# Second adjacency sweep: alternating PSUM accumulators and output buffers by group parity, loop unrolled by two, four whole-precision blocks per group

A Trainium2 kernel in raw Bass, reviewed for correctness before it was run.

## The reference

~~~python
import numpy as np
import jax
import jax.numpy as jnp
def _softmax(x, axis=-1):
    return jax.nn.softmax(x, axis=axis)
def _gelu(x):
    return jax.nn.gelu(x, approximate=True)
def _silu(x):
    return jax.nn.silu(x)
def _sigmoid(x):
    return jax.nn.sigmoid(x)
def _layernorm(x, axis=-1, eps=1e-05):
    m = jnp.mean(x, axis=axis, keepdims=True)
    v = jnp.var(x, axis=axis, keepdims=True)
    return (x - m) / jnp.sqrt(v + eps)
def _scatter_add(tgt, idx, src, axis=0):
    return tgt.at[idx].add(src)
def _segment_sum(src, seg, n):
    return jax.ops.segment_sum(src, seg, n)
kernel_name = 'mk_adj_preln_d2_adj_r2_643c5d'
def setup_inputs(seed: int=0):
    np.random.seed(seed)
    _w = jnp.asarray
    def _rec_inputs():
        import jax
        import jax.numpy as jnp
        _gk = jax.random.key(seed)
        x = -0.000929 + 1 * jax.random.normal(jax.random.fold_in(_gk, 1), (4096, 128), jnp.float32)
        _w = (1.0 + jnp.arange(4096, dtype=jnp.float32)) ** (-0.5)
        _w = _w / _w.mean()
        _pij = jnp.clip(0.00195312 * _w[:, None] * _w[None, :], 0.0, 1.0)
        _a = jax.random.uniform(jax.random.fold_in(_gk, 2), (4096, 4096)) < _pij
        _a = jnp.logical_or(_a, jnp.eye(4096, dtype=bool))
        _af = _a.astype(jnp.float32)
        _af = _af * jax.random.uniform(jax.random.fold_in(_gk, 3), (4096, 4096), jnp.float32, 0.05, 1)
        adj = _af
        return (x, adj)
    x, adj = _rec_inputs()
    def _L0_gnn_setup():
        import jax, jax.numpy as jnp
        import numpy as np
        N, E, D = (4096, 4096, 128)
        key = jax.random.key(seed)
        k1, k2 = jax.random.split(key)
        X = jax.random.normal(k1, (N, D), dtype=jnp.float32)
        H = jax.random.uniform(k2, (N, E), dtype=jnp.float32)
        return {'X': X, 'H': H}
    _L0_gnn_all = _L0_gnn_setup()
    _L0_gnn_in = {k: v for k, v in _L0_gnn_all.items() if k in ()}
    del _L0_gnn_all
    def _L1_gnn_setup():
        import jax, jax.numpy as jnp
        import numpy as np
        N = 8192
        U = 128
        AVG_DEGREE = 32
        key = jax.random.key(seed)
        kx, ka, kw = jax.random.split(key, 3)
        x = jax.random.normal(kx, (N, U), dtype=jnp.float32)
        adj = (jax.random.uniform(ka, (N, N)) < AVG_DEGREE / N).astype(jnp.float32)
        W = jax.random.normal(kw, (U, U), dtype=jnp.float32) * 0.05
        b = jnp.zeros((U,), dtype=jnp.float32)
        return {'x': x, 'adj': adj, 'W': W, 'b': b}
    _L1_gnn_all = _L1_gnn_setup()
    _L1_gnn_in = {k: v for k, v in _L1_gnn_all.items() if k in ('W', 'b')}
    del _L1_gnn_all
    return {'x': x, 'adj': adj, 'L1_gnn_W': _L1_gnn_in['W'], 'L1_gnn_b': _L1_gnn_in['b']}
def reference(x, adj, L1_gnn_W, L1_gnn_b):
    import jax
    import jax.numpy as jnp
    def _L0_gnn_ref(X, H):
        import jax, jax.numpy as jnp
        import numpy as np
        N, E, D = (4096, 4096, 128)
        msg = jnp.matmul(H.T, X)
        inv_deg = 1.0 / H.sum(axis=0)
        inv_deg = jnp.where(jnp.isinf(inv_deg), 0.0, inv_deg)
        return msg * inv_deg[:, None]
    def _L1_gnn_ref(x, adj, W, b):
        import jax, jax.numpy as jnp
        import numpy as np
        N = 8192
        U = 128
        AVG_DEGREE = 32
        adj = jax.lax.stop_gradient(adj)
        neigh1 = adj @ x
        x1 = jax.nn.swish(neigh1 @ W + b)
        neigh2 = adj @ x1
        x2 = jax.nn.swish(neigh2 @ W + b)
        return x2
    h = jnp.maximum(_layernorm(x, axis=-1), 0.0)
    x = x + _L0_gnn_ref(h, adj)
    h = jnp.maximum(_layernorm(x, axis=-1), 0.0)
    x = x + _L1_gnn_ref(h, adj, L1_gnn_W, L1_gnn_b)
    return x
_drawn_inputs = setup_inputs
def setup_inputs(seed=0):
    import zlib
    import numpy as np
    out = dict(_drawn_inputs(seed))
    spreads = {'L1_gnn_b': (0.0, 0.1)}
    factors = {}
    for name, (base, spread) in spreads.items():
        noise = np.random.default_rng([zlib.crc32(name.encode()), seed]).standard_normal(out[name].shape)
        drawn = base * np.exp(spread * noise) if base else spread * noise
        out[name] = jnp.asarray(drawn.astype(out[name].dtype))
    for name, factor in factors.items():
        out[name] = (out[name] * factor).astype(out[name].dtype)
    return out
~~~

## The kernel before

This version passed the check below.

~~~python
import concourse.bass as bass
from concourse import mybir
from contextlib import ExitStack
P = 128
N = 4096
NT = N // P
EPS = 1e-5
FLT_MAX = 3.4028234663852886e38
SLAB = 256
SC = SLAB // P
RG = 8
NG = NT // RG
NS = N // SLAB
ITEMS = NS * NG
UNITS = 2
UT = RG // UNITS
RAW = 3
TRING = 6
LAG = 5
BODY = 12
TURNS = (ITEMS - NG) // BODY
POOL_UNITS = {(0, 1), (2, 1)}
HC = 2
GT = 4
N3G = NT // GT
SB = 32
QUARTERS = 4
QC = N // QUARTERS
BC = QC // (P // SB)
UC = 2
W3 = NT // UC
WQ = W3 // QUARTERS
TURNED3 = 8
RING3 = 4
GROUP = GT * P
EARLY3 = 2
WHOLE3 = (3, 8, 13)
POOL_ROWS = 384
def build(nc, x_in, adj, w_in, b_in, out):
    f32, f32r = mybir.dt.float32, mybir.dt.float32r
    ALU, ACT, AX = mybir.AluOpType, mybir.ActivationFunctionType, mybir.AxisListType
    x_tiles = x_in.rearrange("(t p) d -> p t d", p=P)
    out_tiles = out.rearrange("(t p) d -> p t d", p=P)
    adj_tiles = adj.rearrange("(t p) c -> p t c", p=P)
    adj_blocks = adj.rearrange("(t p) c -> p t c", p=SB)
    ctx = ExitStack()
    with ctx:
        def sb(name, shape, dt=f32, into=ctx):
            return into.enter_context(nc.sbuf_tensor(name, shape, dt))
        def ps(name, shape):
            return ctx.enter_context(nc.psum_tensor(name, shape, f32))
        def sem(name):
            return ctx.enter_context(nc.semaphore(name))
        x = sb("x", [P, NT, P])
        f_hi = sb("f_hi", [P, NT, P], f32r)
        f_lo = sb("f_lo", [P, NT, P], f32r)
        n1T = sb("n1T", [P, N])
        ident = sb("ident", [P, P])
        w = sb("w", [P, P])
        bias = sb("bias", [P, P])
        h2_hi = sb("h2_hi", [P, SC, P], f32r)
        h2_lo = sb("h2_lo", [P, SC, P], f32r)
        msgT = sb("msgT", [P, SLAB])
        u = sb("u", [P, 2, HC, P])
        degp = sb("degp", [P, BODY // NG, SC, NG])
        deg = sb("deg", [P, 5, SC])
        stats = sb("stats", [P, RG, 6])
        mv = sb("mv", [P, HC, 2])
        norm = sb("norm", [P, 4, HC])
        consts = sb("consts", [P, 3])
        mv0 = msgT[:, 0:2 * NT].rearrange("p (t two) -> p t two", two=2)
        norm0 = msgT[:, 2 * NT:6 * NT].rearrange("p (n t) -> p n t", n=4)
        h_rows = n1T[:, :].rearrange("p (t d) -> p t d", d=P)
        UNIT = RG * P
        sweep1, sweep2 = ExitStack(), ExitStack()
        at_hi = sb("at_hi", [P, TRING * SC, UNIT], f32r, into=sweep1)
        at_lo = sb("at_lo", [P, TRING * SC, UNIT], f32r, into=sweep1)
        raw = sb("raw", [P, RAW, RG, SLAB], into=sweep1)
        a_hi = sb("a_hi", [P, UNITS, UT, SLAB], f32r, into=sweep1)
        a_lo = sb("a_lo", [P, UNITS, UT, SLAB], f32r, into=sweep1)
        sweep1.close()
        raw3 = {n: sb(f"raw3_{n}", [P, GROUP // SB, BC], into=sweep2) for n in (2, 3)}
        at3_hi = sb("at3_hi", [P, RING3, UC, GROUP], f32r, into=sweep2)
        turned = {n: sb(f"turned{n}", [P, UC, GROUP], into=sweep2) for n in range(2, TURNED3)}
        tail = sb("tail", [P, 2, GROUP], into=sweep2)
        spare = sb("spare", [P, UNIT], into=sweep2)
        at3_lo = sb("at3_lo", [P, RING3, UC, GROUP], f32r, into=sweep2)
        for n in (0, 1):
            raw3[n] = sb(f"raw3_{n}", [P, GROUP // SB, BC], into=sweep2)
        for n in (0, 1):
            turned[n] = sb(f"turned{n}", [P, UC, GROUP], into=sweep2)
        sweep2.close()
        t_ps = ps("t_ps", [P, 2, RG * P])
        p1_ps = ps("p1_ps", [P, 512])
        m_ps = ps("m_ps", [P, 512])
        p2_ps = ps("p2_ps", [P, 2, 512])
        x_loaded = [sem(f"x_loaded{n}") for n in range(4)]
        bias_loaded = sem("bias_loaded")
        consts_ready = sem("consts_ready")
        pool_const = sem("pool_const")
        raw_loaded = [sem(f"raw_loaded{n}") for n in range(RAW)]
        a_hi_ready = sem("a_hi_ready")
        a_lo_dve = sem("a_lo_dve")
        a_lo_pool = sem("a_lo_pool")
        p1_done = sem("p1_done")
        t_done = sem("t_done")
        at_hi_ready = sem("at_hi_ready")
        at_lo_ready = sem("at_lo_ready")
        p2_done = sem("p2_done")
        n1_summed = sem("n1_summed")
        msgT_copied = sem("msgT_copied")
        msg_turned = sem("msg_turned")
        norm_ready = sem("norm_ready")
        u_ready = sem("u_ready")
        mv_ready = sem("mv_ready")
        pool_step = sem("pool_step")
        h_hi_ready = sem("h_hi_ready")
        h_ready = sem("h_ready")
        n1_zeroed = sem("n1_zeroed")
        h2_ready = sem("h2_ready")
        dve_step = sem("dve_step")
        act_step = sem("act_step")
        xw_done = sem("xw_done")
        z_ready = sem("z_ready")
        silu_done = sem("silu_done")
        x1_ready = sem("x1_ready")
        raw3_loaded = [sem(f"raw3_loaded{n}") for n in range(QUARTERS)]
        t3_done = sem("t3_done")
        at3_hi_ready = sem("at3_hi_ready")
        at3_lo_dve = sem("at3_lo_dve")
        at3_lo_pool = sem("at3_lo_pool")
        m3_done = sem("m3_done")
        n2_copied = sem("n2_copied")
        y_ready = sem("y_ready")
        w_in_y_out = sem("w_in_y_out")
        block = ctx.enter_context(nc.Block())
        def per_item(i, j, rate, extra=0):
            return i * (BODY * rate) + (rate * j + extra)
        def slab_of(i, j):
            return i * (BODY // NG) + j // NG
        def lo_count(i, j, last_u, pool):
            def mine(g, n):
                return ((g, n) in POOL_UNITS) == pool
            per_slab = sum(mine(g, n) for g in range(NG) for n in range(UNITS))
            here = sum(mine(g, n) for g in range(NG) for n in range(UNITS)
                       if (g, n) <= (j % NG, last_u))
            return i * (per_slab * (BODY // NG)) + (per_slab * (j // NG) + here)
        def wait(eng, s, value):
            if not (isinstance(value, int) and value <= 0):
                eng.wait_ge(s, value)
        def wait_lo(eng, i, j, n):
            if (j % NG, n) in POOL_UNITS:
                eng.wait_ge(a_lo_pool, lo_count(i, j, n, True))
            else:
                eng.wait_ge(a_lo_dve, lo_count(i, j, n, False))
        def first_sweep(eng, item):
            for j in range(NG):
                item(0, j)
            with eng.Fori(0, TURNS) as i:
                for j in range(NG, NG + BODY):
                    item(i, j)
        def split_count(g, j):
            return g * (W3 - len(WHOLE3)) + sum(n <= j and n not in WHOLE3 for n in range(W3))
        def turned_free(eng, g, j):
            if isinstance(g, int) and g * W3 + j < TURNED3:
                return
            back = (j - TURNED3) % W3
            if back in WHOLE3:
                eng.wait_ge(m3_done, g * W3 + (j - TURNED3 + 1))
            else:
                used = split_count(g, j - TURNED3) if j >= TURNED3 else split_count(g - 1, back)
                eng.wait_ge(at3_lo_dve, used)
                eng.wait_ge(at3_lo_pool, used)
        def lo3_part(eng, g, j, rows, done):
            eng.wait_ge(at3_hi_ready, split_count(g, j))
            eng.tensor_tensor(at3_lo[:, j % RING3, :, rows], turned[j % TURNED3][:, :, rows],
                              at3_hi[:, j % RING3, :, rows].bitcast(f32), ALU.subtract).then_inc(done, 1)
        def second_sweep(eng, group):
            group(0, True, False)
            with eng.Fori(1, N3G - 1) as g:
                group(g, False, False)
            group(N3G - 1, False, True)
        def a_lo_unit(eng, i, j, n, done):
            eng.wait_ge(a_hi_ready, per_item(i, j, UNITS, n + 1))
            src = raw[:, j % RAW, n * UT:(n + 1) * UT, :]
            eng.tensor_tensor(a_lo[:, n], src, a_hi[:, n].bitcast(f32), ALU.subtract).then_inc(done, 1)
        @block.sync
        def _(sp):
            def load(i, j):
                if j >= RAW:
                    sp.wait_ge(p1_done, per_item(i, j - RAW, UNITS, UNITS))
                g = j % NG
                sp.dma_start(raw[:, j % RAW],
                             adj_tiles[:, g * RG:(g + 1) * RG, bass.ds(slab_of(i, j) * SLAB, SLAB)])\
                  .then_inc(raw_loaded[j % RAW], 16)
            for j in range(NG):
                rows = slice(j * RG, (j + 1) * RG)
                sp.dma_start(x[:, rows], x_tiles[:, rows]).then_inc(x_loaded[j], 16)
                if j < RAW:
                    load(0, j)
            load(0, RAW)
            with sp.Fori(0, TURNS) as i:
                for j in range(NG, NG + BODY):
                    load(i, j)
            def group(g, first, last):
                for q in range(QUARTERS):
                    if first:
                        sp.wait_ge(*[(p1_done, ITEMS * UNITS), (p1_done, ITEMS * UNITS),
                                     (p2_done, 61 + 3), (p2_done, 63 + 3)][q])
                    else:
                        sp.wait_ge(t3_done, g * W3 + WQ * (q + 1 - QUARTERS))
                    for b in range(P // SB):
                        sp.dma_start(raw3[q][b * SB:(b + 1) * SB],
                                     adj_blocks[:, bass.ds(g * (GROUP // SB), GROUP // SB),
                                                q * QC + b * BC:q * QC + (b + 1) * BC])\
                          .then_inc(raw3_loaded[q], 16)
            second_sweep(sp, group)
        @block.tensor
        def _(pe):
            def three(out_ap, hi_w, lo_w, hi_m, lo_m, start, stop):
                pe.matmul(out_ap, hi_w, hi_m, start=start, stop=False)
                pe.matmul(out_ap, hi_w, lo_m, start=False, stop=False)
                return pe.matmul(out_ap, lo_w, hi_m, start=False, stop=stop)
            def transposes(i, j):
                pe.wait_ge(raw_loaded[j % RAW], i * (16 * BODY // RAW) + 16 * (j // RAW + 1))
                for c in range(SC):
                    if j > 0:
                        pe.wait_ge(at_lo_ready, per_item(i, j, SC, SC + c - 1))
                    for t in range(RG):
                        mm = pe.transpose(t_ps[:, c, t * P:(t + 1) * P],
                                          raw[:, j % RAW, t, c * P:(c + 1) * P], ident[:, :])
                    mm.then_inc(t_done, 1)
            def turn_message(i, j):
                pe.wait_ge(msgT_copied, slab_of(i, j))
                for c in range(SC):
                    mm = pe.transpose(m_ps[:, c * P:(c + 1) * P], msgT[:, c * P:(c + 1) * P], ident[:, :])
                mm.then_inc(msg_turned, 1)
            def p1(i, j):
                if j % NG == 0:
                    wait(pe, msgT_copied, slab_of(i, j))
                for n in range(UNITS):
                    if j < NG and isinstance(i, int):
                        pe.wait_ge(h_ready, j * UNITS + n + 1)
                    pe.wait_ge(a_hi_ready, per_item(i, j, UNITS, n + 1))
                    wait_lo(pe, i, j, n)
                    for t in range(UT):
                        r = (j % NG) * RG + n * UT + t
                        mm = three(p1_ps[:, 0:SLAB], f_hi[:, r], f_lo[:, r], a_hi[:, n, t], a_lo[:, n, t],
                                   r == 0, r == NT - 1)
                    mm.then_inc(p1_done, 1)
            def p2(i, j, run, dst=p2_ps, back=1):
                pe.wait_ge(h2_ready, slab_of(i, j) + 2)
                pe.wait_ge(at_lo_ready, per_item(i, j, SC, 2 * SC))
                pe.wait_ge(n1_summed, run + 2 - back)
                halves = dst if dst is p2_ps else dst.rearrange("p (h n) -> p h n", h=2)
                for half in range(2):
                    cols = slice(half * 512, (half + 1) * 512)
                    for c in range(SC):
                        slot = (j % TRING) * SC + c
                        mm = three(halves[:, half], h2_hi[:, c], h2_lo[:, c],
                                   at_hi[:, slot, cols], at_lo[:, slot, cols], c == 0, c == SC - 1)
                mm.then_inc(p2_done, 1)
            pe.wait_ge(consts_ready, 1)
            for j in range(NG):
                transposes(0, j)
                p1(0, j)
            with pe.Fori(0, TURNS) as i:
                for j in range(NG, NG + BODY):
                    transposes(i, j)
                    if j % NG == 0:
                        turn_message(i, j)
                    p1(i, j)
                    p2(i, j - LAG, per_item(i, j, 1, -NG))
            def features_w(dst, nodes, done):
                for t in range(GT):
                    mm = pe.matmul(dst[:, t * P:(t + 1) * P], nodes(t), w[:, :], start=True, stop=True)
                mm.then_inc(done, 1)
            def xw(e):
                pe.wait_ge(n1_summed, ITEMS - 1 + e // 2)
                wait(pe, z_ready, e - 1)
                features_w([p1_ps, m_ps][e % 2], lambda t: n1T[:, (e * GT + t) * P:(e * GT + t + 1) * P], xw_done)
            def m3(g, j, first):
                if first:
                    pe.wait_ge(x1_ready, j // 2 + 1)
                if j == 0 and not first:
                    pe.wait_ge(n2_copied, g)
                acc, start, stop = p2_ps[:, 0, :], j == 0, j == W3 - 1
                if j in WHOLE3:
                    pe.wait_ge(t3_done, g * W3 + (j + 1))
                    for c in range(UC):
                        mm = pe.matmul(acc, n1T[:, (UC * j + c) * P:(UC * j + c + 1) * P],
                                       turned[j % TURNED3][:, c], start=False, stop=False)
                else:
                    pe.wait_ge(at3_hi_ready, split_count(g, j))
                    for c in range(UC):
                        pe.matmul(acc, f_hi[:, UC * j + c], at3_hi[:, j % RING3, c],
                                  start=start and c == 0, stop=False)
                        pe.matmul(acc, f_lo[:, UC * j + c], at3_hi[:, j % RING3, c], start=False, stop=False)
                    pe.wait_ge(at3_lo_dve, split_count(g, j))
                    pe.wait_ge(at3_lo_pool, split_count(g, j))
                    for c in range(UC):
                        mm = pe.matmul(acc, f_hi[:, UC * j + c], at3_lo[:, j % RING3, c],
                                       start=False, stop=stop and c == UC - 1)
                mm.then_inc(m3_done, 1)
            def xw3(g):
                pe.wait_ge(n2_copied, g + 1)
                pe.wait_ge(z_ready, g + 8)
                features_w(p1_ps, lambda t: tail[:, 0, t * P:(t + 1) * P], xw_done)
            pe.wait_ge(w_in_y_out, 16)
            turn_message(0, ITEMS)
            p2(0, ITEMS - LAG, ITEMS - NG)
            pe.wait_ge(at_lo_ready, (ITEMS + 1) * SC)
            for g in range(NG):
                p2(0, ITEMS - NG + g, ITEMS - NG + 1 + g, dst=[t_ps[:, 0, :], p2_ps][g % 2], back=2)
                if g >= 1:
                    xw(2 * g - 2)
                    xw(2 * g - 1)
            xw(6)
            xw(7)
            def group(g, first, last):
                for j in range(W3):
                    m3(g, j, first)
                    if j == 2 and not first:
                        xw3(g - 1)
            second_sweep(pe, group)
            xw3(N3G - 1)
        @block.scalar
        def _(act):
            act.dma_start(w[:, :], w_in).then_inc(w_in_y_out, 16)
            act.dma_start(bias[:, :], b_in.rearrange("(a d) -> a d", a=1).to_broadcast([P, P])).then_inc(bias_loaded, 16)
            def relu(src, dst, hi, scale_shift):
                for t in range(HC):
                    for to in (dst,) if hi is None else (dst, hi):
                        ins = act.activation(to[:, t], src[:, t], ACT.Relu, bias=scale_shift[:, 3, t:t + 1],
                                             scale=scale_shift[:, 2, t:t + 1])
                ins.then_inc(u_ready, 1)
            def head(n):
                act.wait_ge(norm_ready, n * HC // RG + 1)
                tiles = slice(n * HC, (n + 1) * HC)
                relu(x[:, tiles], h_rows[:, tiles], None, norm0[:, :, tiles])
            def item(i, j):
                act.wait_ge(raw_loaded[j % RAW], i * (16 * BODY // RAW) + 16 * (j // RAW + 1))
                for n in range(UNITS):
                    wait(act, p1_done, per_item(i, j, UNITS, n + 1 - UNITS))
                    act.activation(a_hi[:, n], raw[:, j % RAW, n * UT:(n + 1) * UT, :], ACT.Copy)\
                       .then_inc(a_hi_ready, 1)
                if j % NG == 1 and j > NG:
                    slab_relu(slab_of(i, j), per_item(i, j - 1, 1, -NG + 2))
                if j == 0:
                    for n in range(RG // HC):
                        head(n)
                if j >= NG:
                    act.wait_ge(p2_done, per_item(i, j, 1, -NG + 1))
                for c in range(SC):
                    act.wait_ge(t_done, per_item(i, j, SC, c + 1))
                    act.activation(at_hi[:, (j % TRING) * SC + c, :], t_ps[:, c, :], ACT.Copy,
                                   accum_out=degp[:, (j // NG) % (BODY // NG), c, j % NG:j % NG + 1])\
                       .then_inc(at_hi_ready, 1)
                if j < NG - 1:
                    for n in range((j + 1) * RG // HC, (j + 2) * RG // HC):
                        head(n)
                if j % NG == NG - 1:
                    act.wait_ge(p1_done, per_item(i, j, UNITS, UNITS))
                    wait(act, msg_turned, slab_of(i, j))
                    act.activation(msgT[:, :], p1_ps[:, 0:SLAB], ACT.Copy).then_inc(msgT_copied, 1)
            def slab_relu(s, p2_before):
                act.wait_ge(norm_ready, s + NG)
                act.wait_ge(h2_ready, s)
                act.wait_ge(p2_done, p2_before)
                relu(u[:, 1], u[:, 0], h2_hi, norm)
            first_sweep(act, item)
            slab_relu(NS, ITEMS - NG + 2)
            act.wait_ge(p1_done, ITEMS * UNITS)
            def x1_hi(e):
                act.wait_ge(z_ready, e + 1)
                z = n1T[:, e * GROUP:(e + 1) * GROUP]
                act.activation(z, z, ACT.Silu).then_inc(act_step, 1)
                act.wait_ge(act_step, e + 1)
                act.activation(f_hi[:, e * GT:(e + 1) * GT], z.rearrange("p (t d) -> p t d", d=P), ACT.Copy)\
                   .then_inc(silu_done, 1)
            def hi3(g, j):
                if j in WHOLE3:
                    return
                act.wait_ge(t3_done, g * W3 + (j + 1))
                if not (isinstance(g, int) and g * W3 + j < RING3):
                    act.wait_ge(m3_done, g * W3 + (j - RING3 + 1))
                act.activation(at3_hi[:, j % RING3], turned[j % TURNED3][:, :, :], ACT.Copy)\
                   .then_inc(at3_hi_ready, 1)
            for e in range(4):
                x1_hi(e)
            for j in range(EARLY3):
                hi3(0, j)
            for e in range(4, 8):
                x1_hi(e)
            def group(g, first, last):
                for j in range(EARLY3 if first else 0, W3):
                    hi3(g, j)
                    if j == 1 and not first:
                        copy_n2(g - 1)
                    if j == 6 and not first:
                        silu3(g - 1)
                    if j == 11 and not first:
                        store(g - 1)
            def store(g):
                act.wait_ge(y_ready, g + 1)
                act.dma_start(out_tiles[:, bass.ds(g * GT, GT), :],
                              tail[:, 1].rearrange("p (t d) -> p t d", d=P)).then_inc(w_in_y_out, 16)
            def copy_n2(g):
                act.wait_ge(m3_done, (g + 1) * W3)
                act.wait_ge(p2_done, 63 + 3)
                act.wait_ge(xw_done, g + 8)
                act.activation(tail[:, 0], p2_ps[:, 0, :], ACT.Copy).then_inc(n2_copied, 1)
            def silu3(g):
                act.wait_ge(z_ready, g + 9)
                z = tail[:, 1]
                act.activation(z, z, ACT.Silu).then_inc(silu_done, 1)
            second_sweep(act, group)
            copy_n2(N3G - 1)
            silu3(N3G - 1)
            store(N3G - 1)
            act.wait_ge(w_in_y_out, 16 * (N3G + 1))
        SLAB_STEPS = 7
        HEAD_STEPS = NG
        @block.vector
        def _(dve):
            def chained(base):
                count = [0]
                def step(ins, between=lambda: None):
                    count[0] += 1
                    ins.then_inc(dve_step, 1)
                    between()
                    dve.wait_ge(dve_step, base + count[0])
                return step, count
            def statistics(step, src, dst, n):
                for t in range(n):
                    ins = dve.bn_stats(stats[:, t, :], src[:, t])
                step(ins)
                for t in range(n):
                    ins = dve.bn_aggr(dst[:, t, :], stats[:, t, :])
                ins.then_inc(mv_ready, 1)
            head_step, head_count = chained(0)
            def head_statistics(b):
                dve.wait_ge(x_loaded[b], 16)
                wait(dve, mv_ready, b)
                tiles = slice(b * RG, (b + 1) * RG)
                statistics(head_step, x[:, tiles], mv0[:, tiles], RG)
            def head_split(n):
                dve.wait_ge(u_ready, (n + 1) * UT // HC)
                tiles = slice(n * UT, (n + 1) * UT)
                dve.tensor_copy(f_hi[:, tiles], h_rows[:, tiles]).then_inc(h_hi_ready, 1)
            def slab_norm(i, j, work):
                s = slab_of(i, j)
                turn = (j // NG - 1) % (BODY // NG)
                chain, count = chained((s - 1) * SLAB_STEPS + HEAD_STEPS)
                def step(ins, n=None):
                    chain(ins, (lambda: work(n)) if n is not None else lambda: None)
                dve.wait_ge(at_hi_ready, per_item(i, j, SC))
                dve.wait_ge(u_ready, s - 1 + NT // HC)
                total, inv, clamped, finite, inv_deg = (deg[:, n, :] for n in range(5))
                step(dve.tensor_reduce(total, degp[:, turn], AX.X, ALU.add), 0)
                step(dve.reciprocal(inv, total), 1)
                step(dve.tensor_scalar(clamped, inv, -FLT_MAX, FLT_MAX, ALU.max, ALU.min), 2)
                step(dve.tensor_tensor(finite, inv, clamped, ALU.is_equal), 3)
                step(dve.tensor_tensor(inv_deg, clamped, finite, ALU.mult), 4)
                dve.wait_ge(msg_turned, s)
                for c in range(SC):
                    row = x[:, bass.ds((s - 1) * SC + c, 1), :]
                    ins = dve.scalar_tensor_tensor(
                        out=u[:, 1, c:c + 1, :], in0=m_ps[:, c * P:(c + 1) * P].rearrange("p (a d) -> p a d", a=1),
                        scalar=inv_deg[:, c:c + 1], in1=row, op0=ALU.mult, op1=ALU.add)
                step(ins)
                for c in range(SC):
                    ins = dve.bn_stats(stats[:, c, :], u[:, 1, c])
                step(ins)
                dve.tensor_scalar(x[:, bass.ds((s - 1) * SC, SC), :], u[:, 1], 1.0, None, ALU.mult)
                for c in range(SC):
                    ins = dve.bn_aggr(mv[:, c, :], stats[:, c, :])
                ins.then_inc(mv_ready, 1)
                assert count[0] == SLAB_STEPS
            def sum_n1(j, run, src=None):
                dve.wait_ge(p2_done, run + 1)
                g = (j - 6) % NG
                rows = n1T[:, g * QC:(g + 1) * QC].rearrange("p (m b c) -> p b m c", b=P // SB, c=SB)
                new = (p2_ps[:, :, :].rearrange("p h n -> p (h n)") if src is None else src).rearrange("p (b m c) -> p b m c", b=P // SB, c=SB)
                dve.tensor_tensor(rows, new, rows, ALU.add)\
                   .then_inc(n1_summed, 1)
            def item(i, j):
                if j == NG - 1:
                    dve.memset(p2_ps[:, :, :], 0.0).then_inc(p2_done, 1)
                if j == 0:
                    head_statistics(0)
                if j < NG - 1:
                    head_statistics(j + 1)
                def work(n):
                    if n < UNITS and (j % NG, n) not in POOL_UNITS:
                        a_lo_unit(dve, i, j, n, a_lo_dve)
                    if n == UNITS and j == 0:
                        for unit in range(UNITS):
                            head_split(unit)
                    if n == UNITS and j >= NG:
                        sum_n1(j, per_item(i, j, 1, -NG))
                    if n > UNITS:
                        c = n - UNITS - 1
                        slot = (j % TRING) * SC + c
                        dve.wait_ge(at_hi_ready, per_item(i, j, SC, c + 1))
                        dve.tensor_tensor(at_lo[:, slot, :], t_ps[:, c, :], at_hi[:, slot, :].bitcast(f32),
                                          ALU.subtract).then_inc(at_lo_ready, 1)
                if j % NG == 0 and j > 0:
                    slab_norm(i, j, work)
                else:
                    for n in range(UNITS + 1 + SC):
                        work(n)
                if j < NG - 1:
                    for n in range(UNITS):
                        head_split((j + 1) * UNITS + n)
                if j == NG - 1:
                    dve.wait_ge(n1_zeroed, NG)
            first_sweep(dve, item)
            slab_norm(0, ITEMS, lambda n: None)
            dve.wait_ge(bias_loaded, 16)
            sum_n1(ITEMS, ITEMS - NG)
            sum_n1(ITEMS + 1, ITEMS - NG + 1)
            def add_bias(src, dst, done):
                four = "p (t d) -> p t d"
                dve.tensor_tensor(dst.rearrange(four, d=P), src.rearrange(four, d=P),
                                  bias[:, :].rearrange("p (a d) -> p a d", a=1).to_broadcast([P, GT, P]),
                                  ALU.add).then_inc(done, 1)
            def turn3(g, j):
                if j % WQ == 0:
                    dve.wait_ge(raw3_loaded[j // WQ], (g + 1) * 16 * (P // SB))
                if isinstance(g, int) and g == 0 and j == 2:
                    dve.wait_ge(p2_done, 63 + 3)
                turned_free(dve, g, j)
                m = (j % WQ) * UC
                src = raw3[j // WQ][:, :, m * SB:(m + UC) * SB].rearrange("p t (m c) -> p m t c", c=SB)
                dst = turned[j % TURNED3][:, :, :].rearrange("p m (t r) -> p m t r", r=SB)
                dve.transpose(dst, src).then_inc(t3_done, 1)
            def lo3_dve(g, j):
                if j not in WHOLE3:
                    lo3_part(dve, g, j, slice(POOL_ROWS, GROUP), at3_lo_dve)
            for g in range(NG):
                sum_n1(ITEMS + 2 + g, ITEMS - NG + 2 + g, [t_ps[:, 0, :], None][g % 2])
                if g == NG - 2:
                    for j in range(EARLY3):
                        turn3(0, j)
                    for j in range(EARLY3 - 1):
                        lo3_dve(0, j)
                for e in (2 * g, 2 * g + 1):
                    dve.wait_ge(xw_done, e + 1)
                    add_bias([p1_ps, m_ps][e % 2][:, :], n1T[:, e * GROUP:(e + 1) * GROUP], z_ready)
            def group(g, first, last):
                for j in range(EARLY3 if first else 0, W3):
                    turn3(g, j)
                    if j > 0:
                        lo3_dve(g, j - 1)
                    elif not first:
                        lo3_dve(g - 1, W3 - 1)
                    if j == 5 and not first:
                        bias3(g - 1)
                    if j == 9 and not first:
                        residual(g - 1)
            def bias3(g):
                dve.wait_ge(xw_done, g + 9)
                dve.wait_ge(w_in_y_out, g * 16 + 16)
                add_bias(p1_ps[:, :], tail[:, 1], z_ready)
            def residual(g):
                dve.wait_ge(silu_done, g + 9)
                y = tail[:, 1].rearrange("p (t d) -> p t d", d=P)
                dve.tensor_tensor(y, y, x[:, bass.ds(g * GT, GT), :], ALU.add).then_inc(y_ready, 1)
            second_sweep(dve, group)
            lo3_dve(N3G - 1, W3 - 1)
            bias3(N3G - 1)
            residual(N3G - 1)
        @block.gpsimd
        def _(pool):
            for n, value in enumerate((EPS, -1.0, -0.5)):
                pool.memset(consts[:, n:n + 1], value)
            pool.memset(ident[:, :], 0.0).then_inc(pool_const, 1)
            pool.wait_ge(pool_const, 1)
            pool.affine_select(out=ident[:, :], in_=ident[:, :], compare_op=ALU.not_equal, fill=1.0,
                               base=0, pattern=[[-1, P]], channel_multiplier=1).then_inc(consts_ready, 1)
            pool.memset(h2_hi[:, :, :].bitcast(f32), 0.0)
            pool.memset(h2_lo[:, :, :].bitcast(f32), 0.0).then_inc(at_lo_ready, SC)
            last = (TRING - 1) * SC
            pool.memset(at_hi[:, last:last + SC, :].bitcast(f32), 0.0)
            pool.memset(at_lo[:, last:last + SC, :].bitcast(f32), 0.0).then_inc(h2_ready, 1)
            def zeros(j):
                pool.wait_ge(h_ready, (j + 1) * UNITS)
                pool.memset(n1T[:, j * QC:(j + 1) * QC], 0.0).then_inc(n1_zeroed, 1)
            def scale_shift(stat, dst, n, before):
                eps, minus, power = (consts[:, m:m + 1].to_broadcast([P, n]) for m in range(3))
                pool.tensor_tensor(dst[:, 0], stat[:, :, 1], eps, ALU.add)
                pool.tensor_tensor(dst[:, 1], stat[:, :, 0], minus, ALU.mult).then_inc(pool_step, 1)
                pool.wait_ge(pool_step, before + 1)
                pool.tensor_tensor(dst[:, 2], dst[:, 0], power, ALU.pow).then_inc(pool_step, 1)
                pool.wait_ge(pool_step, before + 2)
                pool.tensor_tensor(dst[:, 3], dst[:, 1], dst[:, 2], ALU.mult).then_inc(norm_ready, 1)
            def head(b):
                pool.wait_ge(mv_ready, b + 1)
                tiles = slice(b * RG, (b + 1) * RG)
                scale_shift(mv0[:, tiles], norm0[:, :, tiles], RG, 2 * b)
            def head_lo(n):
                pool.wait_ge(h_hi_ready, n + 1)
                tiles = slice(n * UT, (n + 1) * UT)
                pool.tensor_tensor(f_lo[:, tiles], h_rows[:, tiles], f_hi[:, tiles].bitcast(f32),
                                   ALU.subtract).then_inc(h_ready, 1)
            def split_h2(i, j):
                s = slab_of(i, j)
                pool.wait_ge(mv_ready, s + NG)
                scale_shift(mv, norm, HC, (NG + s - 1) * 2)
                pool.wait_ge(u_ready, s + NT // HC)
                pool.tensor_tensor(h2_lo[:, :, :], u[:, 0], h2_hi[:, :, :].bitcast(f32), ALU.subtract)\
                    .then_inc(h2_ready, 1)
            def item(i, j):
                if j == 0:
                    head(0)
                if j < NG - 1:
                    head(j + 1)
                for n in range(UNITS):
                    if (j % NG, n) in POOL_UNITS:
                        a_lo_unit(pool, i, j, n, a_lo_pool)
                    if j == 0:
                        head_lo(n)
                if j < NG - 1:
                    for n in range(UNITS):
                        head_lo((j + 1) * UNITS + n)
                if j < NG:
                    zeros(j)
                if j % NG == 0 and j > 0:
                    split_h2(i, j)
            first_sweep(pool, item)
            split_h2(0, ITEMS)
            def x1_lo(e):
                pool.wait_ge(silu_done, e + 1)
                at = slice(e * GT, (e + 1) * GT)
                pool.tensor_tensor(f_lo[:, at], n1T[:, e * GROUP:(e + 1) * GROUP].rearrange("p (t d) -> p t d", d=P),
                                   f_hi[:, at].bitcast(f32), ALU.subtract).then_inc(x1_ready, 1)
            def lo3_pool(g, j):
                if j not in WHOLE3:
                    lo3_part(pool, g, j, slice(0, POOL_ROWS), at3_lo_pool)
            for e in range(4):
                x1_lo(e)
            for j in range(EARLY3):
                lo3_pool(0, j)
            for e in range(4, 8):
                x1_lo(e)
            def group(g, first, last):
                for j in range(EARLY3 if first else 0, W3):
                    lo3_pool(g, j)
            second_sweep(pool, group)
_INS = ["x", "adj", "L1_gnn_W", "L1_gnn_b"]
def kernel(**inputs):
    import numpy as _np
    import concourse.bacc as _bacc
    from concourse import mybir as _mybir
    from concourse.bass_utils import run_bass_kernel_spmd as _run
    nc = _bacc.Bacc("TRN2", target_bir_lowering=False, num_devices=1)
    arrays, args = {}, []
    for name in _INS:
        a = _np.ascontiguousarray(inputs[name])
        arrays[f"in_{name}_dram"] = a
        args.append(nc.dram_tensor(f"in_{name}_dram", a.shape, _mybir.dt.from_np(a.dtype), kind="ExternalInput").ap())
    args.append(nc.dram_tensor("out_dram", (N, P), _mybir.dt.float32, kind="ExternalOutput").ap())
    build(nc, *args)
    r = _run(nc, [arrays], core_ids=[0])
    return r.results[0]["out_dram"]
~~~

## The change

The second adjacency sweep accumulates each 512-node group over 16 blocks. The change alternates the accumulator between the two banks of `p2_ps`, so TensorE can start the next group while ScalarE still copies the previous one. The output staging in `tail` gets a second slot with its own completion semaphore, so a store may overlap the next group's epilogue. The loop is unrolled by two to make the parity static, and a fourth block per group goes through the plain fp32 matmul to relieve the split work on ScalarE, VectorE and GpSimd.

~~~diff
--- before.py
+++ after.py
@@ -33,9 +33,9 @@
 TURNED3 = 8
 RING3 = 4
 GROUP = GT * P
 EARLY3 = 2
-WHOLE3 = (3, 8, 13)
+WHOLE3 = (3, 7, 11, 14)
 POOL_ROWS = 384
 def build(nc, x_in, adj, w_in, b_in, out):
     f32, f32r = mybir.dt.float32, mybir.dt.float32r
     ALU, ACT, AX = mybir.AluOpType, mybir.ActivationFunctionType, mybir.AxisListType
@@ -81,10 +81,10 @@
         sweep1.close()
         raw3 = {n: sb(f"raw3_{n}", [P, GROUP // SB, BC], into=sweep2) for n in (2, 3)}
         at3_hi = sb("at3_hi", [P, RING3, UC, GROUP], f32r, into=sweep2)
         turned = {n: sb(f"turned{n}", [P, UC, GROUP], into=sweep2) for n in range(2, TURNED3)}
-        tail = sb("tail", [P, 2, GROUP], into=sweep2)
-        spare = sb("spare", [P, UNIT], into=sweep2)
+        tail = sb("tail", [P, 3, GROUP], into=sweep2)
+        spare = sb("spare", [P, GROUP], into=sweep2)
         at3_lo = sb("at3_lo", [P, RING3, UC, GROUP], f32r, into=sweep2)
         for n in (0, 1):
             raw3[n] = sb(f"raw3_{n}", [P, GROUP // SB, BC], into=sweep2)
         for n in (0, 1):
@@ -94,9 +94,8 @@
         p1_ps = ps("p1_ps", [P, 512])
         m_ps = ps("m_ps", [P, 512])
         p2_ps = ps("p2_ps", [P, 2, 512])
         x_loaded = [sem(f"x_loaded{n}") for n in range(4)]
-        bias_loaded = sem("bias_loaded")
         consts_ready = sem("consts_ready")
         pool_const = sem("pool_const")
         raw_loaded = [sem(f"raw_loaded{n}") for n in range(RAW)]
         a_hi_ready = sem("a_hi_ready")
@@ -131,9 +130,9 @@
         at3_lo_pool = sem("at3_lo_pool")
         m3_done = sem("m3_done")
         n2_copied = sem("n2_copied")
         y_ready = sem("y_ready")
-        w_in_y_out = sem("w_in_y_out")
+        y_out = [sem("w_in_y_out"), sem("b_in_y_out")]
         block = ctx.enter_context(nc.Block())
         def per_item(i, j, rate, extra=0):
             return i * (BODY * rate) + (rate * j + extra)
         def slab_of(i, j):
@@ -175,12 +174,13 @@
             eng.wait_ge(at3_hi_ready, split_count(g, j))
             eng.tensor_tensor(at3_lo[:, j % RING3, :, rows], turned[j % TURNED3][:, :, rows],
                               at3_hi[:, j % RING3, :, rows].bitcast(f32), ALU.subtract).then_inc(done, 1)
         def second_sweep(eng, group):
-            group(0, True, False)
-            with eng.Fori(1, N3G - 1) as g:
-                group(g, False, False)
-            group(N3G - 1, False, True)
+            group(0, 0, True)
+            with eng.Fori(1, N3G - 1, 2) as g:
+                group(g, 1, False)
+                group(g + 1, 0, False)
+            group(N3G - 1, 1, False)
         def a_lo_unit(eng, i, j, n, done):
             eng.wait_ge(a_hi_ready, per_item(i, j, UNITS, n + 1))
             src = raw[:, j % RAW, n * UT:(n + 1) * UT, :]
             eng.tensor_tensor(a_lo[:, n], src, a_hi[:, n].bitcast(f32), ALU.subtract).then_inc(done, 1)
@@ -201,9 +201,9 @@
             load(0, RAW)
             with sp.Fori(0, TURNS) as i:
                 for j in range(NG, NG + BODY):
                     load(i, j)
-            def group(g, first, last):
+            def group(g, parity, first):
                 for q in range(QUARTERS):
                     if first:
                         sp.wait_ge(*[(p1_done, ITEMS * UNITS), (p1_done, ITEMS * UNITS),
                                      (p2_done, 61 + 3), (p2_done, 63 + 3)][q])
@@ -278,14 +278,12 @@
             def xw(e):
                 pe.wait_ge(n1_summed, ITEMS - 1 + e // 2)
                 wait(pe, z_ready, e - 1)
                 features_w([p1_ps, m_ps][e % 2], lambda t: n1T[:, (e * GT + t) * P:(e * GT + t + 1) * P], xw_done)
-            def m3(g, j, first):
+            def m3(g, parity, j, first):
                 if first:
                     pe.wait_ge(x1_ready, j // 2 + 1)
-                if j == 0 and not first:
-                    pe.wait_ge(n2_copied, g)
-                acc, start, stop = p2_ps[:, 0, :], j == 0, j == W3 - 1
+                acc, start, stop = p2_ps[:, parity, :], j == 0, j == W3 - 1
                 if j in WHOLE3:
                     pe.wait_ge(t3_done, g * W3 + (j + 1))
                     for c in range(UC):
                         mm = pe.matmul(acc, n1T[:, (UC * j + c) * P:(UC * j + c + 1) * P],
@@ -305,9 +303,9 @@
             def xw3(g):
                 pe.wait_ge(n2_copied, g + 1)
                 pe.wait_ge(z_ready, g + 8)
                 features_w(p1_ps, lambda t: tail[:, 0, t * P:(t + 1) * P], xw_done)
-            pe.wait_ge(w_in_y_out, 16)
+            pe.wait_ge(y_out[0], 16)
             turn_message(0, ITEMS)
             p2(0, ITEMS - LAG, ITEMS - NG)
             pe.wait_ge(at_lo_ready, (ITEMS + 1) * SC)
             for g in range(NG):
@@ -316,19 +314,19 @@
                     xw(2 * g - 2)
                     xw(2 * g - 1)
             xw(6)
             xw(7)
-            def group(g, first, last):
+            def group(g, parity, first):
                 for j in range(W3):
-                    m3(g, j, first)
+                    m3(g, parity, j, first)
                     if j == 2 and not first:
                         xw3(g - 1)
             second_sweep(pe, group)
             xw3(N3G - 1)
         @block.scalar
         def _(act):
-            act.dma_start(w[:, :], w_in).then_inc(w_in_y_out, 16)
-            act.dma_start(bias[:, :], b_in.rearrange("(a d) -> a d", a=1).to_broadcast([P, P])).then_inc(bias_loaded, 16)
+            act.dma_start(w[:, :], w_in).then_inc(y_out[0], 16)
+            act.dma_start(bias[:, :], b_in.rearrange("(a d) -> a d", a=1).to_broadcast([P, P])).then_inc(y_out[1], 16)
             def relu(src, dst, hi, scale_shift):
                 for t in range(HC):
                     for to in (dst,) if hi is None else (dst, hi):
                         ins = act.activation(to[:, t], src[:, t], ACT.Relu, bias=scale_shift[:, 3, t:t + 1],
@@ -391,35 +389,36 @@
             for j in range(EARLY3):
                 hi3(0, j)
             for e in range(4, 8):
                 x1_hi(e)
-            def group(g, first, last):
+            def group(g, parity, first):
                 for j in range(EARLY3 if first else 0, W3):
                     hi3(g, j)
-                    if j == 1 and not first:
-                        copy_n2(g - 1)
+                    if j == 2 and not first:
+                        copy_n2(g - 1, 1 - parity)
                     if j == 6 and not first:
-                        silu3(g - 1)
-                    if j == 11 and not first:
-                        store(g - 1)
-            def store(g):
+                        silu3(g - 1, 1 - parity)
+                    if j == 9 and not first:
+                        store(g - 1, 1 - parity)
+            def store(g, parity):
                 act.wait_ge(y_ready, g + 1)
                 act.dma_start(out_tiles[:, bass.ds(g * GT, GT), :],
-                              tail[:, 1].rearrange("p (t d) -> p t d", d=P)).then_inc(w_in_y_out, 16)
-            def copy_n2(g):
+                              tail[:, 1 + parity].rearrange("p (t d) -> p t d", d=P)).then_inc(y_out[parity], 16)
+            def copy_n2(g, parity):
                 act.wait_ge(m3_done, (g + 1) * W3)
                 act.wait_ge(p2_done, 63 + 3)
                 act.wait_ge(xw_done, g + 8)
-                act.activation(tail[:, 0], p2_ps[:, 0, :], ACT.Copy).then_inc(n2_copied, 1)
-            def silu3(g):
+                act.activation(tail[:, 0], p2_ps[:, parity, :], ACT.Copy).then_inc(n2_copied, 1)
+            def silu3(g, parity):
                 act.wait_ge(z_ready, g + 9)
-                z = tail[:, 1]
+                z = tail[:, 1 + parity]
                 act.activation(z, z, ACT.Silu).then_inc(silu_done, 1)
             second_sweep(act, group)
-            copy_n2(N3G - 1)
-            silu3(N3G - 1)
-            store(N3G - 1)
-            act.wait_ge(w_in_y_out, 16 * (N3G + 1))
+            copy_n2(N3G - 1, 1)
+            silu3(N3G - 1, 1)
+            store(N3G - 1, 1)
+            for stores in y_out:
+                act.wait_ge(stores, 16 * (N3G // 2 + 1))
         SLAB_STEPS = 7
         HEAD_STEPS = NG
         @block.vector
         def _(dve):
@@ -516,9 +515,9 @@
                 if j == NG - 1:
                     dve.wait_ge(n1_zeroed, NG)
             first_sweep(dve, item)
             slab_norm(0, ITEMS, lambda n: None)
-            dve.wait_ge(bias_loaded, 16)
+            dve.wait_ge(y_out[1], 16)
             sum_n1(ITEMS, ITEMS - NG)
             sum_n1(ITEMS + 1, ITEMS - NG + 1)
             def add_bias(src, dst, done):
                 four = "p (t d) -> p t d"
@@ -547,31 +546,31 @@
                         lo3_dve(0, j)
                 for e in (2 * g, 2 * g + 1):
                     dve.wait_ge(xw_done, e + 1)
                     add_bias([p1_ps, m_ps][e % 2][:, :], n1T[:, e * GROUP:(e + 1) * GROUP], z_ready)
-            def group(g, first, last):
+            def group(g, parity, first):
                 for j in range(EARLY3 if first else 0, W3):
                     turn3(g, j)
                     if j > 0:
                         lo3_dve(g, j - 1)
                     elif not first:
                         lo3_dve(g - 1, W3 - 1)
                     if j == 5 and not first:
-                        bias3(g - 1)
-                    if j == 9 and not first:
-                        residual(g - 1)
-            def bias3(g):
+                        bias3(g - 1, 1 - parity)
+                    if j == 8 and not first:
+                        residual(g - 1, 1 - parity)
+            def bias3(g, parity):
                 dve.wait_ge(xw_done, g + 9)
-                dve.wait_ge(w_in_y_out, g * 16 + 16)
-                add_bias(p1_ps[:, :], tail[:, 1], z_ready)
-            def residual(g):
+                dve.wait_ge(y_out[parity], g * 8 + (16 - 8 * parity))
+                add_bias(p1_ps[:, :], tail[:, 1 + parity], z_ready)
+            def residual(g, parity):
                 dve.wait_ge(silu_done, g + 9)
-                y = tail[:, 1].rearrange("p (t d) -> p t d", d=P)
+                y = tail[:, 1 + parity].rearrange("p (t d) -> p t d", d=P)
                 dve.tensor_tensor(y, y, x[:, bass.ds(g * GT, GT), :], ALU.add).then_inc(y_ready, 1)
             second_sweep(dve, group)
             lo3_dve(N3G - 1, W3 - 1)
-            bias3(N3G - 1)
-            residual(N3G - 1)
+            bias3(N3G - 1, 1)
+            residual(N3G - 1, 1)
         @block.gpsimd
         def _(pool):
             for n, value in enumerate((EPS, -1.0, -0.5)):
                 pool.memset(consts[:, n:n + 1], value)
@@ -643,9 +642,9 @@
             for j in range(EARLY3):
                 lo3_pool(0, j)
             for e in range(4, 8):
                 x1_lo(e)
-            def group(g, first, last):
+            def group(g, parity, first):
                 for j in range(EARLY3 if first else 0, W3):
                     lo3_pool(g, j)
             second_sweep(pool, group)
 _INS = ["x", "adj", "L1_gnn_W", "L1_gnn_b"]
~~~

## The check

The check is the build for the chip, then a run in the instruction-level simulator with its race detector on. The run must end, and the outputs must be finite and agree with the reference within bounds. The ways it can end:

A. it passes
B. a data race: two accesses to the same memory (SBUF, PSUM or DRAM) that nothing orders, a PSUM bank conflict among them
C. a semaphore race: a wait that different increments can meet, or an increment or clear that is not ordered with a wait and can change what the wait sees
D. deadlock or hang: instructions wait on each other for ever, whether the build finds the cycle, the simulator stops, or the run times out
E. NaN or inf turns up in an output or on the way
F. wrong values: finite, but they differ from the reference by more than the check allows
G. a read of memory that was never written or still holds another tile's data, or an access out of bounds
H. the build refuses the kernel: no space, an operand or instruction that the hardware rules do not allow, or a check of the builder such as low-precision accumulation
I. the chip stops the program with an error

## The review, before the run

**Loop coverage.** `eng.Fori(1, N3G - 1, 2)` with N3G = 8 gives g = 1, 3, 5. The groups are therefore 0, (1,2), (3,4), (5,6), 7, with parities 0,1,0,1,0,1,0,1. The closing calls use group 7 with parity 1, which matches. The code assumes that the third argument of `Fori` is the step.

**Accumulator reuse.** This is the place that deserves the least trust, because `pe.wait_ge(n2_copied, g)` before the first block is gone.
- Group g writes `p2_ps[:, parity, :]`, last read by `copy_n2(g-2)`. In group g-1, after j = 2, TensorE runs `xw3(g-2)`, which waits `n2_copied` ≥ g-1. That is exactly that copy, and program order puts `m3(g,0)` after it.
- Group 1 takes bank half 1, last read by the final `sum_n1`. `xw(6)` waits `n1_summed` ≥ 64-1+3 = 66, and the total is 60+2+4 = 66.
- The two halves are 2 KiB each, so the copy reads a different bank from the one being written.

**Output slots.** `bias3` waits `y_out[parity]` ≥ `g * 8 + (16 - 8 * parity)`.
- Even g needs the w load plus g/2 stores, 16+8g. Odd g needs the bias load plus (g-1)/2 stores, 8+8g. Both match.
- The final waits are 16·5 = 80 on each semaphore: one load and four stores.
- Two stores never share a semaphore in flight. `store(2)` follows `y_ready`, which follows `bias3(2)`, which has already seen 32.
- The waits at 16 for w and bias precede the first store on each semaphore through the `y_ready` chain.

**`tail[:, 0]` and `p1_ps`.** `copy_n2(g)` waits `xw_done` ≥ g+8, so `xw3(g-1)` has read the slot. `xw3(g)` waits `z_ready` ≥ g+8, so `bias3(g-1)` has read the bank.

**WHOLE3 = (3, 7, 11, 14).** Twelve split blocks remain per group, and `split_count` follows the length.
- Ring `turned` (8 slots): j = 3 waits for m3(g-1,11), j = 6 waits g·16-1 for m3(g-1,14), j = 11 waits g·16+4, and j = 15 waits g·16+8. Each is the TensorE read of the old occupant. Other slots wait for both lo counters, which themselves follow the hi copy.
- Ring `at3_hi`/`at3_lo` (4 slots): slot 3 is now used by j = 15 only. Its wait on m3(g,11) implies the earlier m3(g-1,15). j = 2 waits for m3(g-1,14), past occupant 10. For split blocks, `m3_done` implies that both lo parts have finished.
- Blocks 0 and 15 stay split, so the `start` and `stop` flags are still issued.

**Deadlock.** One group, followed across engines:
- ScalarE does hi3(g,2), then `copy_n2(g-1)`, which needs m3(g-1,15). That needs the lo part issued by VectorE at j = 0.
- TensorE does m3(g,2), then `xw3(g-1)`. VectorE has issued lo(g,2) at j = 3, before `bias3(g-1)` at j = 5.
- `silu3` after hi3(g,6) needs m3(g,2), turn3(g,6) and `bias3`. `residual` at j = 8 needs that `silu3`. `store` at j = 9 follows turn3(g,9), which comes after `residual`. There is no cycle.
- turn3(g,11) and turn3(g,15) need m3(g,3) and m3(g,7), whose inputs VectorE has already issued.

**SBUF overlay.** `tail` plus `spare` was 4+4 KiB and is now 6+2 KiB, so `at3_lo` keeps its address. `tail` lies over `at_lo` slots 6 and 7, last read by p2(63). `copy_n2` still waits `p2_done` ≥ 66. The new `tail[:, 2]` is first written by `bias3(1)`, causally later, and is read only after that.

**Other checks.**
- Dynamic bounds: g+1 reaches at most 6 in the loop, and group 7 ends at tile 32 of `x`. `adj_blocks` ends at 7·16+16 = 128.
- The semaphore count is unchanged: `bias_loaded` goes and one is added.
- Numerics: block 14 and the rest of the whole set use fp32 `n1T`, finished before `x1_ready`. This is no less precise than the split form.
- Stores to `out` cover disjoint rows, so two in flight do not conflict.

Chances: A 90%, B 3%, C 1.5%, D 2%, E 0.5%, F 1%, G 0.5%, H 1.3%, I 0.2%.
Forecast: A

## The result

The version passed the check.

## An earlier try

An earlier version of this change failed with a semaphore race:

~~~text
SemaphoreRace: DVE (I-3596) waits for semaphore $145 wb_in_y_out >= 48, which can be met by Activation (I-2752) (incremented it to 48) and also by Activation (I-2840) (incremented it to 64): on hardware the wait may pass after either.
~~~

From that version to this one:

~~~diff
--- before.py
+++ after.py
@@ -131,7 +131,7 @@
         m3_done = sem("m3_done")
         n2_copied = sem("n2_copied")
         y_ready = sem("y_ready")
-        wb_in_y_out = sem("wb_in_y_out")
+        y_out = [sem("w_in_y_out"), sem("b_in_y_out")]
         block = ctx.enter_context(nc.Block())
         def per_item(i, j, rate, extra=0):
             return i * (BODY * rate) + (rate * j + extra)
@@ -304,7 +304,7 @@
                 pe.wait_ge(n2_copied, g + 1)
                 pe.wait_ge(z_ready, g + 8)
                 features_w(p1_ps, lambda t: tail[:, 0, t * P:(t + 1) * P], xw_done)
-            pe.wait_ge(wb_in_y_out, 32)
+            pe.wait_ge(y_out[0], 16)
             turn_message(0, ITEMS)
             p2(0, ITEMS - LAG, ITEMS - NG)
             pe.wait_ge(at_lo_ready, (ITEMS + 1) * SC)
@@ -324,8 +324,8 @@
             xw3(N3G - 1)
         @block.scalar
         def _(act):
-            act.dma_start(w[:, :], w_in).then_inc(wb_in_y_out, 16)
-            act.dma_start(bias[:, :], b_in.rearrange("(a d) -> a d", a=1).to_broadcast([P, P])).then_inc(wb_in_y_out, 16)
+            act.dma_start(w[:, :], w_in).then_inc(y_out[0], 16)
+            act.dma_start(bias[:, :], b_in.rearrange("(a d) -> a d", a=1).to_broadcast([P, P])).then_inc(y_out[1], 16)
             def relu(src, dst, hi, scale_shift):
                 for t in range(HC):
                     for to in (dst,) if hi is None else (dst, hi):
@@ -402,7 +402,7 @@
             def store(g, parity):
                 act.wait_ge(y_ready, g + 1)
                 act.dma_start(out_tiles[:, bass.ds(g * GT, GT), :],
-                              tail[:, 1 + parity].rearrange("p (t d) -> p t d", d=P)).then_inc(wb_in_y_out, 16)
+                              tail[:, 1 + parity].rearrange("p (t d) -> p t d", d=P)).then_inc(y_out[parity], 16)
             def copy_n2(g, parity):
                 act.wait_ge(m3_done, (g + 1) * W3)
                 act.wait_ge(p2_done, 63 + 3)
@@ -416,7 +416,8 @@
             copy_n2(N3G - 1, 1)
             silu3(N3G - 1, 1)
             store(N3G - 1, 1)
-            act.wait_ge(wb_in_y_out, 16 * (N3G + 2))
+            for stores in y_out:
+                act.wait_ge(stores, 16 * (N3G // 2 + 1))
         SLAB_STEPS = 7
         HEAD_STEPS = NG
         @block.vector
@@ -515,7 +516,7 @@
                     dve.wait_ge(n1_zeroed, NG)
             first_sweep(dve, item)
             slab_norm(0, ITEMS, lambda n: None)
-            dve.wait_ge(wb_in_y_out, 32)
+            dve.wait_ge(y_out[1], 16)
             sum_n1(ITEMS, ITEMS - NG)
             sum_n1(ITEMS + 1, ITEMS - NG + 1)
             def add_bias(src, dst, done):
@@ -559,7 +560,7 @@
                         residual(g - 1, 1 - parity)
             def bias3(g, parity):
                 dve.wait_ge(xw_done, g + 9)
-                dve.wait_ge(wb_in_y_out, g * 16 + 16)
+                dve.wait_ge(y_out[parity], g * 8 + (16 - 8 * parity))
                 add_bias(p1_ps[:, :], tail[:, 1 + parity], z_ready)
             def residual(g, parity):
                 dve.wait_ge(silu_done, g + 9)
~~~

## Why

**Store semaphores.** The runs decide this place, because an earlier version failed there. It already alternated `tail[:, 1 + parity]`, but counted both loads and every store on one semaphore.

- The two loads bring that semaphore to 32, `store(0)` to 48 and `store(1)` to 64.
- `bias3(g)` waited for `g * 16 + 16`, which is 48 only for g = 2. It meant "`store(0)` has left slot 1".
- With two slots, `bias3(1)` waits only for 32, so nothing makes `store(1)` wait for `store(0)` to land. `store(1)` is issued in ScalarE's group 2, and `bias3(2)` stands in VectorE's group 3.
- Both stores can therefore be in flight at that wait. The tool says so: the wait "can be met by" the increment to 48 "and also by" the one to 64.
- The skill's DMA page describes the same hazard: when two DMAs in flight share a semaphore, the later one's early engine completions can fill the earlier one's count. `bias3(2)` could then overwrite `tail[:, 1]` while `store(0)` still reads it. That corruption itself is not run.

The passing version gives each slot its own semaphore through `.then_inc(y_out[parity], 16)`. `bias3` waits with `dve.wait_ge(y_out[parity], g * 8 + (16 - 8 * parity))`, which is 16, 16, 32, 32, 48, 48, 64, 64 for g = 0 to 7. Each value is one load plus the earlier stores of that parity.

The next store on the same semaphore cannot start early. `store(2)` waits for `y_ready`, which follows `bias3(2)` in VectorE's order, and that wait has already seen 32. So each semaphore has at most one store in flight. The kernel before the change had this property with one slot and one semaphore. The second slot removed it until the semaphore was split too.

The two loads are safe for the same reason. `pe.wait_ge(y_out[0], 16)` stands before every `xw3`, and so before `store(0)`. `dve.wait_ge(y_out[1], 16)` stands before `residual(1)`, and so before `store(1)`.

**The wait taken out of `m3`.** Group g writes `p2_ps[:, parity, :]`, which `copy_n2(g-2)` read last. TensorE ran `xw3(g-2)` after j = 2 of group g-1, and that waits `pe.wait_ge(n2_copied, g + 1)` with its own g, which is this copy. For group 1, `xw(6)` has waited for `n1_summed` at 66, so the last `sum_n1` has left the bank. Dropping the wait while keeping `p2_ps[:, 0, :]` would let a matmul overwrite a bank ScalarE is copying; that is not run.

**Rings under the new `WHOLE3`.** Counts of split blocks go through `split_count`, which uses `W3 - len(WHOLE3)` = 12 per group. A `turned` slot last held by a whole block waits on `m3_done`; any other waits on both lo counters. `at3` slot 3 now holds block 15 only, and its wait on m3(g,11) covers m3(g-1,15). Blocks 0 and 15 stay split, so `start` and `stop` are still issued. A whole block at 0 would lose the start flag, because that branch passes `start=False`; that is not run.

**Layout.** `tail` and `spare` still fill 8 KiB together (6 + 2 instead of 4 + 4), so `at3_lo` keeps its place over the first sweep's buffers.

**Not settled.** No run leaves out any of the other orderings, so those explanations rest on reading the code. That the third argument of `Fori` is the step is supported only by the right result over all eight groups. No timing is shown, so any gain is unknown.

## On a chip

A simulator pass does not show how stores really overlap or how much time the second accumulator saves; no hardware run is shown. That a wait for a DMA's full count is enough on trn2 rests on the skill's DMA page, and that the two accumulator halves are separate 2 KiB banks rests on its PSUM page and the shape `[P, 2, 512]`.

## The review in hindsight

The forecast was right. The step that decides it is "Two stores never share a semaphore in flight. `store(2)` follows `y_ready`, which follows `bias3(2)`, which has already seen 32." That is exactly the property the earlier try lacked. The review backed it with the counts per parity and with the chain that keeps both load waits ahead of the first store.

It put its least trust in the removed `n2_copied` wait, while the fault the earlier try showed lay in the store semaphores. Both places were closed with a line of code, so the ranking did no harm.

One point was left as an assumption: that the third argument of `Fori` is the step. Nothing printed defines it, and only the pass supports it.

## What to carry to other kernels

When a second buffer slot lets two DMAs be in flight together, check their completion semaphore as well as the buffer: a wait for part of a running count does not show that an earlier transfer has landed while a later one on the same semaphore may be in flight. Give each slot its own semaphore, and show that the next DMA on it is issued only after the wait for the previous one has passed. Then recompute each wait value from what that semaphore alone receives, initial loads included.
